# Input tile loads split into two halves with their own semaphores, the second tile's load moved into the preamble, and the scalar engine's load wait dropped

A Trainium2 kernel in raw Bass, reviewed for correctness before it was run.

## The reference

~~~python
import numpy as np
import jax
import jax.numpy as jnp
def _softmax(x, axis=-1):
    return jax.nn.softmax(x, axis=axis)
def _gelu(x):
    return jax.nn.gelu(x, approximate=True)
def _silu(x):
    return jax.nn.silu(x)
def _sigmoid(x):
    return jax.nn.sigmoid(x)
def _layernorm(x, axis=-1, eps=1e-05):
    m = jnp.mean(x, axis=axis, keepdims=True)
    v = jnp.var(x, axis=axis, keepdims=True)
    return (x - m) / jnp.sqrt(v + eps)
def _scatter_add(tgt, idx, src, axis=0):
    return tgt.at[idx].add(src)
def _segment_sum(src, seg, n):
    return jax.ops.segment_sum(src, seg, n)
kernel_name = 'mk_rec_standalone_d1_rec_r8_745814'
def setup_inputs(seed: int=0):
    np.random.seed(seed)
    _w = jnp.asarray
    def _rec_inputs():
        import jax
        import jax.numpy as jnp
        _rk = jax.random.key(seed)
        r_x0 = -0.000292821 + 1.00034 * jax.random.normal(jax.random.fold_in(_rk, 1), (512, 32, 64), jnp.float32)
        return r_x0
    r_x0 = _rec_inputs()
    def _L0_rec_setup():
        import jax, jax.numpy as jnp
        import numpy as np
        B, M, D = (256, 32, 64)
        SIZES = (128, 128, 128)
        def _cin(x0, Ws, bs):
            h = x0
            outs = []
            n = len(Ws)
            for i in range(n):
                H = h.shape[1]
                Wk = Ws[i].reshape(Ws[i].shape[0], H, M)
                xk = jax.nn.relu(jnp.einsum('bhd,bmd,ohm->bod', h, x0, Wk) + bs[i][None, :, None])
                if i != n - 1:
                    half = xk.shape[1] // 2
                    outs.append(xk[:, :half])
                    h = xk[:, half:]
                else:
                    outs.append(xk)
            return jnp.concatenate([o.sum(axis=-1) for o in outs], axis=1)
        key = jax.random.key(seed)
        ks = jax.random.split(key, 7)
        x0 = jax.random.normal(ks[0], (B, M, D), dtype=jnp.float32)
        inp = {'x0': x0}
        prev = M
        for i, s in enumerate(SIZES):
            inp[f'W{i + 1}'] = jax.random.normal(ks[1 + 2 * i], (s, prev * M), dtype=jnp.float32) * 0.05
            inp[f'b{i + 1}'] = jnp.zeros((s,), dtype=jnp.float32)
            prev = s // 2 if i != len(SIZES) - 1 else s
        return inp
    _L0_rec_all = _L0_rec_setup()
    _L0_rec_in = {k: v for k, v in _L0_rec_all.items() if k in ('W1', 'b1', 'W2', 'b2', 'W3', 'b3')}
    del _L0_rec_all
    return {'r_x0': r_x0, 'L0_rec_W1': _L0_rec_in['W1'], 'L0_rec_b1': _L0_rec_in['b1'], 'L0_rec_W2': _L0_rec_in['W2'], 'L0_rec_b2': _L0_rec_in['b2'], 'L0_rec_W3': _L0_rec_in['W3'], 'L0_rec_b3': _L0_rec_in['b3']}
def reference(r_x0, L0_rec_W1, L0_rec_b1, L0_rec_W2, L0_rec_b2, L0_rec_W3, L0_rec_b3):
    import jax
    import jax.numpy as jnp
    def _L0_rec_ref(x0, W1, b1, W2, b2, W3, b3):
        import jax, jax.numpy as jnp
        import numpy as np
        B, M, D = (256, 32, 64)
        SIZES = (128, 128, 128)
        def _cin(x0, Ws, bs):
            h = x0
            outs = []
            n = len(Ws)
            for i in range(n):
                H = h.shape[1]
                Wk = Ws[i].reshape(Ws[i].shape[0], H, M)
                xk = jax.nn.relu(jnp.einsum('bhd,bmd,ohm->bod', h, x0, Wk) + bs[i][None, :, None])
                if i != n - 1:
                    half = xk.shape[1] // 2
                    outs.append(xk[:, :half])
                    h = xk[:, half:]
                else:
                    outs.append(xk)
            return jnp.concatenate([o.sum(axis=-1) for o in outs], axis=1)
        return _cin(x0, (W1, W2, W3), (b1, b2, b3))
    y = _L0_rec_ref(r_x0, L0_rec_W1, L0_rec_b1, L0_rec_W2, L0_rec_b2, L0_rec_W3, L0_rec_b3)
    return y
_drawn_inputs = setup_inputs
def setup_inputs(seed=0):
    import zlib
    import numpy as np
    out = dict(_drawn_inputs(seed))
    spreads = {'L0_rec_b1': (0.0, 0.34), 'L0_rec_b2': (0.0, 0.398), 'L0_rec_b3': (0.0, 0.358)}
    factors = {}
    for name, (base, spread) in spreads.items():
        noise = np.random.default_rng([zlib.crc32(name.encode()), seed]).standard_normal(out[name].shape)
        drawn = base * np.exp(spread * noise) if base else spread * noise
        out[name] = jnp.asarray(drawn.astype(out[name].dtype))
    for name, factor in factors.items():
        out[name] = (out[name] * factor).astype(out[name].dtype)
    return out
~~~

## The kernel before

This version passed the check below.

~~~python
import concourse.bass as bass
from concourse import mybir
from contextlib import ExitStack
import numpy as np
B, M, D = 512, 32, 64
HID, OUT = 64, 128
TOK = B * D
T = 512
BT = T // D
TILES = TOK // T
BLK = 32
NB = 128 // BLK
XC = M // NB
C1 = 5
SUMMED = range(1, 13)
C23 = 2 * XC
G = 4
JG = G // 2
Q = C23 // G
PLAIN = 2
SPLIT = [0, 1, 3]
BY_POOL = {1: [0, 1], 2: [0, 3]}
BY_DVE = {1: [3], 2: [1]}
XSLOTS, WSLOTS, SSLOTS = 4, 2, 3
XP_SLOT = [0, 1, 2, 0, 1, 2, 0, 1]
FIRST, LAST = 4, TILES
ADDS = {
    "wide": (1, 1, 1),
    "split": (0, len(SPLIT), len(SPLIT)),
    "pool": (0, len(BY_POOL[1]), len(BY_POOL[2])),
    "dve": (0, len(BY_DVE[1]), len(BY_DVE[2])),
    "xp": (0, Q, Q),
}
def shift_rows():
    p = np.arange(128)
    s = NB * np.arange(XC)[None, :] + (p // BLK)[:, None]
    return (p % BLK)[:, None], ((p % BLK)[:, None] + s) % M
class Step:
    def __init__(self, i, at):
        self.i, self.at = i, at
        self.in_loop = not isinstance(i, int)
    def earlier(self, steps):
        return Step(self.i - steps, self.at - steps)
    def has(self, layer):
        return self.in_loop or 0 <= self.at - layer < TILES
    def tile(self, layer):
        return self.i - layer
    def before(self, what):
        adds = ADDS[what]
        if self.in_loop:
            per, less = sum(adds), sum(n * layer for layer, n in enumerate(adds))
            return self.i * per - less, self.at * per - less
        n = sum(adds[layer] * (0 <= k - layer < TILES) for k in range(self.at) for layer in range(3))
        return n, n
    def number(self, what, layer, k):
        k += sum(ADDS[what][below] for below in range(layer) if self.has(below))
        n, at = self.before(what)
        return n + k, at + k
def cin_kernel(nc, xpad, w1, w1t, w2, w3, bias, ident_in, out):
    f32, f32r = mybir.dt.float32, mybir.dt.float32r
    ALU, ACT, AX = mybir.AluOpType, mybir.ActivationFunctionType, mybir.AxisListType
    NS = len(SPLIT)
    ctx = ExitStack()
    with ctx:
        def sb(name, shape, dt=f32):
            return ctx.enter_context(nc.sbuf_tensor(name, shape, dt))
        def sem(name):
            return ctx.enter_context(nc.semaphore(name))
        W1 = sb("W1", [128, C1, OUT])
        WF = sb("WF", [128, 2, G, OUT])
        WH = sb("WH", [128, 2, NS, G, OUT], f32r)
        WL = sb("WL", [128, 2, NS, G, OUT], f32r)
        bias_sb = sb("bias_sb", [128, 3])
        ident = sb("ident", [128, 128])
        X = sb("X", [128, XSLOTS, XC, T])
        XD = sb("XD", [128, 2, T])
        H = [sb("H2", [128, 1, 2, T]), sb("H3", [128, 2, 2, T])]
        ZW = sb("ZW", [128, WSLOTS, G, T])
        ZN = sb("ZN", [128, T])
        ZS = sb("ZS", [128, SSLOTS, G, T])
        ZH = sb("ZH", [128, SSLOTS, G, T], f32r)
        ZL = sb("ZL", [128, SSLOTS, G, T], f32r)
        SUMS = sb("SUMS", [128, 3, B])
        W1T = ZW[:, 0, :, 0:OUT]
        WS = ZS[:, 0:2, 0:NS, :].rearrange("p w n (g o) -> p w n g o", g=G)
        OUTS = XD[:, :, :].rearrange("p a (b c) -> p (a b) c", b=2)
        ACC = [ctx.enter_context(nc.psum_tensor(f"ACC{n}", [128, T], f32)) for n in range(2)]
        XP = ctx.enter_context(nc.psum_tensor("XP", [128, 3, JG, T], f32))
        TR = [XP[:, n // JG, n % JG, :] for n in range(B // 128)]
        w1_loaded, w1t_loaded = sem("w1_loaded"), sem("w1t_loaded")
        ws_loaded = [sem("ws_loaded2"), sem("ws_loaded3")]
        wf_loaded = [sem("wf_loaded2"), sem("wf_loaded3")]
        small_loaded = sem("small_loaded")
        w1_summed, w_high, w_low = sem("w1_summed"), sem("w_high"), sem("w_low")
        x_loaded = [sem(f"x_loaded{n}") for n in range(XSLOTS)]
        xd_loaded = [sem(f"xd_loaded{n}") for n in range(2)]
        xp_ready = sem("xp_ready")
        wide_ready, wide_used = sem("wide_ready"), sem("wide_used")
        narrow_ready, narrow_used = sem("narrow_ready"), sem("narrow_used")
        prod_ready, high_ready = sem("prod_ready"), sem("high_ready")
        low_by_pool, low_by_dve = sem("low_by_pool"), sem("low_by_dve")
        split_used = sem("split_used")
        relu_done = [sem(f"relu_done{n}") for n in range(3)]
        summed = sem("summed")
        h_copied = [[sem("h_copied2")], [sem("h_copied3_0"), sem("h_copied3_1")]]
        tr_done, outs_ready, stored = sem("tr_done"), sem("outs_ready"), sem("stored")
        block = ctx.enter_context(nc.Block())
        def wait_product(engine, step, layer, q):
            if q == PLAIN:
                engine.wait_ge(wide_ready, step.number("wide", layer, 0)[0] + 1)
            else:
                engine.wait_ge(prod_ready, step.number("split", layer, SPLIT.index(q))[0] + 1)
        def wait_low(engine, step, layer, q):
            if q in BY_POOL[layer]:
                engine.wait_ge(low_by_pool, step.number("pool", layer, BY_POOL[layer].index(q))[0] + 1)
            else:
                engine.wait_ge(low_by_dve, step.number("dve", layer, BY_DVE[layer].index(q))[0] + 1)
        def wait_split_free(engine, step, layer, q):
            n, at = step.number("split", layer, SPLIT.index(q))
            if at >= SSLOTS:
                engine.wait_ge(split_used, n - SSLOTS + 1)
        def last_user(step, layer, key, same):
            users = [(step.earlier(back), l, k) for back in range(4) for l in (2, 1, 0) for k in reversed(range(Q))
                     if step.at >= back and step.earlier(back).has(l) and (back or (l, k) < (layer, key))]
            return next((u for u in users if same(*u)), None)
        def acc_of(step, layer):
            return (step.at + layer) % 2
        def steps(engine, body):
            for i in range(FIRST):
                body(Step(i, i))
            with engine.Fori(FIRST, LAST - XSLOTS + 1, XSLOTS) as i:
                for u in range(XSLOTS):
                    body(Step(i + u, FIRST + u))
            for i in range(LAST, TILES + 3):
                body(Step(i, i))
        @block.sync
        def _(sp):
            def load_x(t, at):
                slot = at % XSLOTS
                for k in range(NB):
                    src = bass.AP(xpad.tensor, k * TOK + t * T, [[TOK, BLK], [NB * TOK, XC], [1, T]])
                    sp.dma_start(X[BLK * k:BLK * k + BLK, slot, :, :], src).then_inc(x_loaded[slot], 16)
            def load_xd(t, at):
                for k in range(NB):
                    src = bass.AP(xpad.tensor, t * T, [[TOK, BLK], [1, T]])
                    sp.dma_start(XD[BLK * k:BLK * k + BLK, at % 2, :], src).then_inc(xd_loaded[at % 2], 16)
            def copy_hidden(step, layer):
                slots = h_copied[layer]
                slot = (step.at - layer) % len(slots)
                sp.wait_ge(relu_done[layer], step.tile(layer) + 1)
                lay0, lay1 = H[layer][:, slot, 0, :], H[layer][:, slot, 1, :]
                src = HID if layer == 0 else 0
                sp.dma_start(lay0[HID - src:2 * HID - src, :], lay0[src:src + HID, :]).then_inc(slots[slot], 16)
                for p in range(0, 128, BLK):
                    half = src + (BLK if p % HID == 0 else 0)
                    sp.dma_start(lay1[p:p + BLK, :], lay0[half:half + BLK, :]).then_inc(slots[slot], 16)
            sp.dma_start(W1[:, :, :], w1).then_inc(w1_loaded, 16)
            sp.dma_start(W1T, w1t).then_inc(w1t_loaded, 16)
            load_xd(0, 0)
            load_x(0, 0)
            sp.dma_start(bias_sb[:, :], bias).then_inc(small_loaded, 16)
            sp.dma_start(ident[:, :], ident_in).then_inc(small_loaded, 16)
            for w, wd in enumerate((w2, w3)):
                for n, q in enumerate(SPLIT):
                    sp.dma_start(WS[:, w, n, :, :], wd[:, G * q:G * q + G, :]).then_inc(ws_loaded[w], 16)
                sp.dma_start(WF[:, w, :, :], wd[:, G * PLAIN:G * PLAIN + G, :]).then_inc(wf_loaded[w], 16)
            def body(step):
                if step.in_loop or step.at + 1 < TILES:
                    if step.at >= 1:
                        sp.wait_ge(narrow_ready, step.i)
                        if step.at >= 3:
                            sp.wait_ge(xp_ready, step.before("xp")[0])
                    load_xd(step.i + 1, step.at + 1)
                    load_x(step.i + 1, step.at + 1)
                for layer in (0, 1):
                    if step.has(layer):
                        copy_hidden(step, layer)
            steps(sp, body)
            for n in range(B // 128):
                sp.wait_ge(outs_ready, n + 1)
                sp.dma_start(out[128 * n:128 * n + 128, :], OUTS[:, n, :]).then_inc(stored, 16)
            sp.wait_ge(stored, 16 * (B // 128))
        @block.vector
        def _(dve):
            dve.wait_ge(w1_loaded, 16)
            dve.wait_ge(w1t_loaded, 16)
            for p0, p1, j0, j1 in ((32, 64, 0, 1), (64, 128, 0, 1), (0, 128, 1, 3), (0, 32, 3, 4)):
                w = W1[p0:p1, j0:j1, :]
                nc.vector.tensor_tensor(w, w, W1T[p0:p1, j0:j1, :], ALU.add).then_inc(w1_summed, 1)
            dve.wait_ge(w1_summed, 4)
            def wide_slot(step, layer):
                n, at = step.number("wide", layer, 0)
                if at >= WSLOTS:
                    dve.wait_ge(wide_used, n - WSLOTS + 1)
                return ZW[:, at % WSLOTS, :, :]
            def layer1(step):
                t, at = step.tile(0), step.at
                dve.wait_ge(xd_loaded[at % 2], 16 * NB * (t // 2 + 1))
                dve.wait_ge(x_loaded[at % XSLOTS], 16 * NB * (t // XSLOTS + 1))
                x, xd = X[:, at % XSLOTS, :, :], XD[:, at % 2, :]
                p, c = xd.ap
                four = bass.AP(xd.tensor, xd.offset, [list(p), [0, G], list(c)])
                nc.vector.tensor_tensor(wide_slot(step, 0), four, x[:, 0:G, :], ALU.mult).then_inc(wide_ready, 1)
                if at >= 1:
                    dve.wait_ge(narrow_used, t)
                nc.vector.tensor_tensor(ZN[:, :], xd, x[:, G, :], ALU.mult).then_inc(narrow_ready, 1)
            def product(step, layer, q):
                t, at, slots = step.tile(layer), step.at - layer, h_copied[layer - 1]
                if q == 0:
                    dve.wait_ge(slots[at % len(slots)], 16 * (1 + NB) * (t // len(slots) + 1))
                dve.wait_ge(xp_ready, step.number("xp", layer, q)[0] + 1)
                h, x = H[layer - 1][:, at % len(slots), :, :], XP[:, XP_SLOT[Q * (layer - 1) + q], :, :]
                p, a, c = h.ap
                h = bass.AP(h.tensor, h.offset, [list(p), list(a), [0, JG], list(c)])
                p, j, c = x.ap
                x = bass.AP(x.tensor, x.offset, [list(p), [0, 2], list(j), list(c)])
                if q == PLAIN:
                    to, done = wide_slot(step, layer), wide_ready
                else:
                    at = step.number("split", layer, SPLIT.index(q))[1]
                    if at >= SSLOTS:
                        before = last_user(step, layer, q, lambda s, l, k: l and k in SPLIT
                                           and (at - s.number("split", l, SPLIT.index(k))[1]) % SSLOTS == 0)
                        wait_low(dve, *before)
                    to, done = ZS[:, at % SSLOTS, :, :], prod_ready
                to = to.rearrange("p (a j) t -> p a j t", a=2)
                nc.vector.tensor_tensor(to, h, x, ALU.mult).then_inc(done, 1)
            def low(step, layer, q):
                n, at = step.number("split", layer, SPLIT.index(q))
                wait_split_free(dve, step, layer, q)
                dve.wait_ge(high_ready, n + 1)
                nc.vector.tensor_tensor(ZL[:, at % SSLOTS, :, :], ZS[:, at % SSLOTS, :, :], ZH[:, at % SSLOTS, :, :],
                                        ALU.subtract).then_inc(low_by_dve, 1)
            def sums(step):
                dve.wait_ge(relu_done[2], step.tile(3) + 1)
                acc = ACC[acc_of(step.earlier(1), 2)][:, :]
                nc.vector.reduce_sum(SUMS[:, 2, bass.ds(BT * step.tile(3), BT)], acc.rearrange("p (b d) -> p b d", d=D),
                                     AX.X).then_inc(summed, 1)
            def gather(n):
                dve.wait_ge(tr_done, n + 1)
                tr, o = TR[n], OUTS[:, n, :]
                nc.vector.tensor_copy(o[:, 0:HID], tr[:, 0:HID])
                nc.vector.tensor_copy(o[:, HID:2 * HID], tr[:, OUT + HID:2 * OUT])
                nc.vector.tensor_copy(o[:, OUT:2 * OUT], tr[:, 2 * OUT:3 * OUT]).then_inc(outs_ready, 1)
            def body(step):
                if not step.in_loop and step.at == 1:
                    for w in range(2):
                        dve.wait_ge(w_high, w + 1)
                        nc.vector.tensor_tensor(WL[:, w, :, :, :], WS[:, w, :, :, :], WH[:, w, :, :, :],
                                                ALU.subtract).then_inc(w_low, 1)
                    dve.wait_ge(w_low, 2)
                if step.has(0):
                    layer1(step)
                for q in (0, 1, 2) if step.has(1) else ():
                    product(step, 1, q)
                if step.has(3) and step.has(1):
                    sums(step)
                if step.has(1):
                    product(step, 1, 3)
                if step.has(2):
                    product(step, 2, 0)
                if step.has(1):
                    low(step, 1, 3)
                if step.has(2):
                    for q in (1, 2, 3):
                        product(step, 2, q)
                    low(step, 2, 1)
                if step.has(3) and not step.has(1):
                    if not step.has(2):
                        for n in range(B // 128 - 1):
                            gather(n)
                    sums(step)
            steps(dve, body)
            gather(B // 128 - 1)
        @block.gpsimd
        def _(pool):
            def body(step):
                for layer in (1, 2):
                    for q in BY_POOL[layer] if step.has(layer) else ():
                        n, at = step.number("split", layer, SPLIT.index(q))
                        wait_split_free(pool, step, layer, q)
                        pool.wait_ge(high_ready, n + 1)
                        nc.gpsimd.tensor_tensor(ZL[:, at % SSLOTS, :, :], ZS[:, at % SSLOTS, :, :],
                                                ZH[:, at % SSLOTS, :, :], ALU.subtract).then_inc(low_by_pool, 1)
            steps(pool, body)
        @block.scalar
        def _(act):
            for w in range(2):
                act.wait_ge(ws_loaded[w], 16 * NS)
                nc.scalar.activation(WH[:, w, :, :, :], WS[:, w, :, :, :], ACT.Copy).then_inc(w_high, 1)
            act.wait_ge(small_loaded, 32)
            def copy_x(step, layer, q):
                slot, t = XP_SLOT[Q * (layer - 1) + q], step.tile(layer)
                before = last_user(step, layer, q, lambda s, l, k: l and XP_SLOT[Q * (l - 1) + k] == slot)
                if before:
                    wait_product(act, *before)
                if q == 0:
                    act.wait_ge(x_loaded[(step.at - layer) % XSLOTS], 16 * NB * (t // XSLOTS + 1))
                nc.scalar.activation(XP[:, slot, :, :], X[:, (step.at - layer) % XSLOTS, JG * q:JG * q + JG, :],
                                     ACT.Copy).then_inc(xp_ready, 1)
            def high(step, layer, q):
                n, at = step.number("split", layer, SPLIT.index(q))
                wait_split_free(act, step, layer, q)
                act.wait_ge(prod_ready, n + 1)
                nc.scalar.activation(ZH[:, at % SSLOTS, :, :], ZS[:, at % SSLOTS, :, :], ACT.Copy).then_inc(high_ready, 1)
            def relu_hidden(step, layer):
                slot = (step.at - layer) % len(h_copied[layer])
                acc, to = ACC[acc_of(step, layer)], H[layer][:, slot, 0, :]
                for b in range(BT):
                    last = nc.scalar.activation(to[:, D * b:D * b + D], acc[:, D * b:D * b + D], ACT.Relu,
                                                bias=bias_sb[:, layer:layer + 1],
                                                accum_out=SUMS[:, layer, bass.ds(BT * step.tile(layer) + b, 1)])
                last.then_inc(relu_done[layer], 1)
            def relu_last(step):
                act.wait_ge(split_used, step.before("split")[0])
                acc = ACC[acc_of(step.earlier(1), 2)][:, :]
                nc.scalar.activation(acc, acc, ACT.Relu, bias=bias_sb[:, 2:3]).then_inc(relu_done[2], 1)
            def relu_second(step):
                act.wait_ge(split_used, step.number("split", 1, NS - 1)[0] + 1)
                if step.at >= 3:
                    wait_product(act, step.earlier(1), 2, Q - 1)
                relu_hidden(step, 1)
            def body(step):
                if step.has(1):
                    for q in (0, 1, 2):
                        copy_x(step, 1, q)
                if not step.in_loop and step.at == 2:
                    relu_second(step.earlier(1))
                if step.has(1):
                    high(step, 1, 0)
                    copy_x(step, 1, 3)
                if step.has(3) and step.has(1):
                    relu_last(step)
                if step.has(1):
                    high(step, 1, 1)
                for q in (0, 1) if step.has(2) else ():
                    copy_x(step, 2, q)
                if step.has(1):
                    high(step, 1, 3)
                if step.has(0):
                    act.wait_ge(narrow_used, step.tile(0) + 1)
                    if step.has(1):
                        wait_product(act, step, 1, Q - 1)
                    relu_hidden(step, 0)
                if step.has(2):
                    copy_x(step, 2, 2)
                    high(step, 2, 0)
                    copy_x(step, 2, 3)
                    high(step, 2, 1)
                if step.has(1) and step.at >= 2:
                    relu_second(step)
                if step.has(2):
                    high(step, 2, 3)
                if step.has(3) and not step.has(1):
                    relu_last(step)
            steps(act, body)
        @block.tensor
        def _(pe):
            def free_acc(step, layer):
                before = last_user(step, layer, 0, lambda s, l, k: acc_of(s, l) == acc_of(step, layer))
                if before:
                    s, l, _ = before
                    pe.wait_ge(summed if l == 2 else relu_done[l], s.tile(l) + 1)
                return ACC[acc_of(step, layer)]
            def layer1(step):
                acc = free_acc(step, 0)
                if not step.in_loop and step.at == 0:
                    pe.wait_ge(w1_summed, 4)
                n, at = step.number("wide", 0, 0)
                pe.wait_ge(wide_ready, n + 1)
                for g in range(G):
                    last = nc.tensor.matmul(acc[:, :], W1[:, g, :], ZW[:, at % WSLOTS, g, :], start=(g == 0), stop=False)
                last.then_inc(wide_used, 1)
                pe.wait_ge(narrow_ready, step.tile(0) + 1)
                nc.tensor.matmul(acc[:, :], W1[:, G, :], ZN[:, :], start=False, stop=True).then_inc(narrow_used, 1)
            def plain(step, layer, acc):
                n, at = step.number("wide", layer, 0)
                pe.wait_ge(wide_ready, n + 1)
                for g in range(G):
                    last = nc.tensor.matmul(acc[:, :], WF[:, layer - 1, g, :], ZW[:, at % WSLOTS, g, :],
                                            start=(g == 0), stop=False)
                last.then_inc(wide_used, 1)
            def split(step, layer, acc, q):
                k = SPLIT.index(q)
                n, at = step.number("split", layer, k)
                wh, wl = WH[:, layer - 1, k, :, :], WL[:, layer - 1, k, :, :]
                pe.wait_ge(high_ready, n + 1)
                for part in (wl, wh):
                    for g in range(G):
                        nc.tensor.matmul(acc[:, :], part[:, g, :], ZH[:, at % SSLOTS, g, :], start=False, stop=False)
                wait_low(pe, step, layer, q)
                for g in range(G):
                    last = nc.tensor.matmul(acc[:, :], wh[:, g, :], ZL[:, at % SSLOTS, g, :],
                                            start=False, stop=(q == SPLIT[-1] and g == G - 1))
                last.then_inc(split_used, 1)
            def turn(n):
                if n == 0:
                    pe.wait_ge(small_loaded, 32)
                    for layer in (0, 1):
                        pe.wait_ge(relu_done[layer], TILES)
                    pe.wait_ge(summed, 128 * (B // 128 - 1) // BT)
                for layer in range(3):
                    last = nc.tensor.transpose(TR[n][:, OUT * layer:OUT * layer + OUT],
                                               SUMS[:, layer, 128 * n:128 * n + 128], ident[:, :])
                last.then_inc(tr_done, 1)
            def body(step):
                if step.has(0):
                    layer1(step)
                for layer in (1, 2):
                    if not step.has(layer):
                        continue
                    acc = free_acc(step, layer)
                    if not step.in_loop and step.at == layer:
                        pe.wait_ge(wf_loaded[layer - 1], 16)
                        pe.wait_ge(w_low, layer)
                    plain(step, layer, acc)
                    for q in SPLIT:
                        if not step.in_loop and step.at == TILES + 1 and q == SPLIT[-1]:
                            pe.wait_ge(prod_ready, step.number("split", 2, NS - 1)[0] + 1)
                            for n in range(B // 128 - 1):
                                turn(n)
                        split(step, layer, acc, q)
            steps(pe, body)
            pe.wait_ge(summed, TILES)
            turn(B // 128 - 1)
def kernel(**inputs):
    import concourse.bacc as bacc
    from concourse.bass_utils import run_bass_kernel_spmd
    f = {k: np.asarray(v) for k, v in inputs.items()}
    hrow, xrow = shift_rows()
    x = f["r_x0"].transpose(1, 0, 2).reshape(M, TOK)
    xpad = np.concatenate([x, x], axis=0)
    w = f["L0_rec_W1"].reshape(OUT, M, M)
    w1 = w[:, hrow, xrow[:, :C1]].transpose(1, 2, 0)
    w1t = w[:, xrow[:, :G], hrow].transpose(1, 2, 0)
    upper_first = np.r_[HID:OUT, 0:HID]
    def arranged(w, order):
        w = w.reshape(OUT, HID, M)[order]
        half = (np.arange(128) // BLK)[:, None] % 2
        chunks = [w[:, BLK * ((half + lay) % 2) + hrow, xrow[:, j:j + JG]] for j in range(0, XC, JG) for lay in (0, 1)]
        return np.concatenate(chunks, axis=2).transpose(1, 2, 0)
    arrays = {
        "xpad": xpad, "w1": w1, "w1t": w1t,
        "w2": arranged(f["L0_rec_W2"], upper_first), "w3": arranged(f["L0_rec_W3"], np.arange(OUT)),
        "bias": np.stack([f["L0_rec_b1"], f["L0_rec_b2"][upper_first], f["L0_rec_b3"]], axis=1),
        "ident": np.eye(128, dtype=x.dtype),
    }
    arrays = {"in_" + k: np.ascontiguousarray(v) for k, v in arrays.items()}
    nc = bacc.Bacc("TRN2", target_bir_lowering=False, num_devices=1)
    args = [nc.dram_tensor(k, v.shape, mybir.dt.from_np(v.dtype), kind="ExternalInput").ap() for k, v in arrays.items()]
    args.append(nc.dram_tensor("out", (B, 2 * OUT), mybir.dt.float32, kind="ExternalOutput").ap())
    cin_kernel(nc, *args)
    return run_bass_kernel_spmd(nc, [arrays], core_ids=[0]).results[0]["out"]
~~~

## The change

Each X tile is now loaded in two halves of four shifts, each half with its own semaphore per slot. The vector engine can then start the wide layer-1 product once the first four shifts have landed, and waits for the rest only before the narrow product. Tile 1 is queued in the preamble ahead of the third layer's weights, so that its load does not wait behind them. The scalar engine's wait on the tile load is removed, because its wait on `narrow_used` one step earlier already covers it.

~~~diff
--- before.py
+++ after.py
@@ -91,9 +91,9 @@
         ws_loaded = [sem("ws_loaded2"), sem("ws_loaded3")]
         wf_loaded = [sem("wf_loaded2"), sem("wf_loaded3")]
         small_loaded = sem("small_loaded")
         w1_summed, w_high, w_low = sem("w1_summed"), sem("w_high"), sem("w_low")
-        x_loaded = [sem(f"x_loaded{n}") for n in range(XSLOTS)]
+        x_loaded = [[sem(f"x_loaded{n}_{half}") for half in range(2)] for n in range(XSLOTS)]
         xd_loaded = [sem(f"xd_loaded{n}") for n in range(2)]
         xp_ready = sem("xp_ready")
         wide_ready, wide_used = sem("wide_ready"), sem("wide_used")
         narrow_ready, narrow_used = sem("narrow_ready"), sem("narrow_used")
@@ -104,8 +104,10 @@
         summed = sem("summed")
         h_copied = [[sem("h_copied2")], [sem("h_copied3_0"), sem("h_copied3_1")]]
         tr_done, outs_ready, stored = sem("tr_done"), sem("outs_ready"), sem("stored")
         block = ctx.enter_context(nc.Block())
+        def wait_x(engine, step, layer, half):
+            engine.wait_ge(x_loaded[(step.at - layer) % XSLOTS][half], 16 * NB * (step.tile(layer) // XSLOTS + 1))
         def wait_product(engine, step, layer, q):
             if q == PLAIN:
                 engine.wait_ge(wide_ready, step.number("wide", layer, 0)[0] + 1)
             else:
@@ -136,11 +138,14 @@
         @block.sync
         def _(sp):
             def load_x(t, at):
                 slot = at % XSLOTS
-                for k in range(NB):
-                    src = bass.AP(xpad.tensor, k * TOK + t * T, [[TOK, BLK], [NB * TOK, XC], [1, T]])
-                    sp.dma_start(X[BLK * k:BLK * k + BLK, slot, :, :], src).then_inc(x_loaded[slot], 16)
+                for half in range(2):
+                    for k in range(NB):
+                        row = k + NB * G * half
+                        src = bass.AP(xpad.tensor, row * TOK + t * T, [[TOK, BLK], [NB * TOK, G], [1, T]])
+                        sp.dma_start(X[BLK * k:BLK * k + BLK, slot, G * half:G * half + G, :], src)\
+                            .then_inc(x_loaded[slot][half], 16)
             def load_xd(t, at):
                 for k in range(NB):
                     src = bass.AP(xpad.tensor, t * T, [[TOK, BLK], [1, T]])
                     sp.dma_start(XD[BLK * k:BLK * k + BLK, at % 2, :], src).then_inc(xd_loaded[at % 2], 16)
@@ -163,14 +168,16 @@
             for w, wd in enumerate((w2, w3)):
                 for n, q in enumerate(SPLIT):
                     sp.dma_start(WS[:, w, n, :, :], wd[:, G * q:G * q + G, :]).then_inc(ws_loaded[w], 16)
                 sp.dma_start(WF[:, w, :, :], wd[:, G * PLAIN:G * PLAIN + G, :]).then_inc(wf_loaded[w], 16)
+                if w == 0:
+                    load_xd(1, 1)
+                    load_x(1, 1)
             def body(step):
-                if step.in_loop or step.at + 1 < TILES:
-                    if step.at >= 1:
-                        sp.wait_ge(narrow_ready, step.i)
-                        if step.at >= 3:
-                            sp.wait_ge(xp_ready, step.before("xp")[0])
+                if step.in_loop or 1 <= step.at < TILES - 1:
+                    sp.wait_ge(narrow_ready, step.i)
+                    if step.at >= 3:
+                        sp.wait_ge(xp_ready, step.before("xp")[0])
                     load_xd(step.i + 1, step.at + 1)
                     load_x(step.i + 1, step.at + 1)
                 for layer in (0, 1):
                     if step.has(layer):
@@ -195,13 +202,14 @@
                 return ZW[:, at % WSLOTS, :, :]
             def layer1(step):
                 t, at = step.tile(0), step.at
                 dve.wait_ge(xd_loaded[at % 2], 16 * NB * (t // 2 + 1))
-                dve.wait_ge(x_loaded[at % XSLOTS], 16 * NB * (t // XSLOTS + 1))
+                wait_x(dve, step, 0, 0)
                 x, xd = X[:, at % XSLOTS, :, :], XD[:, at % 2, :]
                 p, c = xd.ap
                 four = bass.AP(xd.tensor, xd.offset, [list(p), [0, G], list(c)])
                 nc.vector.tensor_tensor(wide_slot(step, 0), four, x[:, 0:G, :], ALU.mult).then_inc(wide_ready, 1)
+                wait_x(dve, step, 0, 1)
                 if at >= 1:
                     dve.wait_ge(narrow_used, t)
                 nc.vector.tensor_tensor(ZN[:, :], xd, x[:, G, :], ALU.mult).then_inc(narrow_ready, 1)
             def product(step, layer, q):
@@ -289,14 +297,12 @@
                 act.wait_ge(ws_loaded[w], 16 * NS)
                 nc.scalar.activation(WH[:, w, :, :, :], WS[:, w, :, :, :], ACT.Copy).then_inc(w_high, 1)
             act.wait_ge(small_loaded, 32)
             def copy_x(step, layer, q):
-                slot, t = XP_SLOT[Q * (layer - 1) + q], step.tile(layer)
+                slot = XP_SLOT[Q * (layer - 1) + q]
                 before = last_user(step, layer, q, lambda s, l, k: l and XP_SLOT[Q * (l - 1) + k] == slot)
                 if before:
                     wait_product(act, *before)
-                if q == 0:
-                    act.wait_ge(x_loaded[(step.at - layer) % XSLOTS], 16 * NB * (t // XSLOTS + 1))
                 nc.scalar.activation(XP[:, slot, :, :], X[:, (step.at - layer) % XSLOTS, JG * q:JG * q + JG, :],
                                      ACT.Copy).then_inc(xp_ready, 1)
             def high(step, layer, q):
                 n, at = step.number("split", layer, SPLIT.index(q))
~~~

## The check

The check is the build for the chip, then a run in the instruction-level simulator with its race detector on. The run must end, and the outputs must be finite and agree with the reference within bounds. The ways it can end:

A. it passes
B. a data race: two accesses to the same memory (SBUF, PSUM or DRAM) that nothing orders, a PSUM bank conflict among them
C. a semaphore race: a wait that different increments can meet, or an increment or clear that is not ordered with a wait and can change what the wait sees
D. deadlock or hang: instructions wait on each other for ever, whether the build finds the cycle, the simulator stops, or the run times out
E. NaN or inf turns up in an output or on the way
F. wrong values: finite, but they differ from the reference by more than the check allows
G. a read of memory that was never written or still holds another tile's data, or an access out of bounds
H. the build refuses the kernel: no space, an operand or instruction that the hardware rules do not allow, or a check of the builder such as low-precision accumulation
I. the chip stops the program with an error

## The review, before the run

**Removed wait in `copy_x` (riskiest edit).** ACT reads `X[:, (step.at - layer) % XSLOTS, ...]` with no load wait of its own, so the order must come through other engines.
- At step i, layer 1 copies tile i-1. At step i-1 ACT ran `act.wait_ge(narrow_used, step.tile(0) + 1)`, which is narrow_used >= i.
- That increment is PE's narrow matmul for tile i-1, issued after `pe.wait_ge(narrow_ready, step.tile(0) + 1)`.
- DVE raises `narrow_ready` for that tile after `wait_x(dve, step, 0, 0)` and `wait_x(dve, step, 0, 1)`. The chain is both DMA halves, DVE, PE, ACT.
- First case: step 1 copies tile 0. No `before` user exists for XP slots 0 to 2, but ACT passed narrow_used >= 1 in step 0.
- Tail: step 64 copies tile 63, and step 63 waited for 64. Layer 2 copies the tile a step later still.

All four `q` are covered, including q = 2 and 3, which read the second half.

**Half-load addressing.** The old source row for partition 32k+p and shift j was k + p + 4j. The new base is `row = k + NB * G * half` = k + 16·half, plus p + 4g. With j = 4·half + g this is the same row. Destination `G * half:G * half + G` covers 0..3 and 4..7, all of XC = 8. Both sides have shape [32, 4, 512].

**Bounds.** The loop's last step is i = 63, which still loads the unused tile 64. Its largest row is 3 + 16 + 31 + 12 = 62, and the offset of 64·T adds one row, giving 63 of 64. The access is in bounds, as before.

**Semaphore counts.** Each half of a slot gets four DMAs of 16 per tile. The wait is `16 * NB * (step.tile(layer) // XSLOTS + 1)`, so 64 for tile 0 and 128 for tile 4. Each wait needs every increment issued so far. The next load into slot (i+1)%4 is issued only after `sp.wait_ge(narrow_ready, step.i)`, which puts both DVE waits for tile i-3 in the past. No increment can satisfy the wrong wait.

**Which half is read.** The wide product reads `x[:, 0:G, :]`, only half 0. The narrow product reads `x[:, G, :]`, in half 1, after its wait.

**Reuse of X slots.** Tile i+1 overwrites tile i-3, last read by ACT at step i-1. `sp.wait_ge(xp_ready, step.before("xp")[0])` covers every copy before step i. At step 3 it gives 12: four copies from step 1 and eight from step 2. The loop form gives 8i - 12, which agrees.

**Reuse of XD.** Tile i+1 replaces tile i-1, whose narrow product is counted by narrow_ready >= i. The wide product precedes it on DVE.

**Preamble move.** Tile 1 goes to fresh X slot 1 and XD slot 1. The old step 0 issued it without a wait too. The new condition `1 <= step.at < TILES - 1` loads tiles 2, 3 and 4 in steps 1 to 3, so no tile is loaded twice or skipped. Tail steps load nothing, as before.

**Aliases.** `WS` in ZS and `W1T` in ZW keep their waits on `w_high`, `w_low` and `w1_summed`. OUTS shares XD with the extra tile-64 load. No wait names that load, but it keeps its place in the SP queue before the last hidden copies, as in the passing version.

**Deadlock.** SP's preamble has no waits, and DVE's two waits depend only on DMAs already issued or released by the previous narrow product. The removed ACT wait can only loosen progress.

**Build and numerics.** There are four more semaphores, about 40 in all, against the 256 on the core, of which some are reserved. `t` is no longer needed in `copy_x`. The symbolic wait expression has the old form. Values and accumulation order are unchanged.

Least trust: the transitive order that replaces ACT's load wait. Traced at the first, steady and last steps, it holds.

Chances: A 94%, B 2%, C 1%, D 1%, E 0.3%, F 0.5%, G 0.4%, H 0.7%, I 0.1%.

Forecast: A

## The result

The version passed the check.

## Why

The version passes because every edit leaves the order that each access needs in place, either by its own wait or by a chain of other engines' waits; the one order given up, the wide product after the second half, is not needed, since that product reads only `x[:, 0:G, :]`.

**The dropped wait in `copy_x`.** ACT now reads X with no load wait of its own.
- At step i, layer 1 reads tile i-1. At step i-1 ACT had already run `act.wait_ge(narrow_used, step.tile(0) + 1)`, that is narrow_used >= i.
- PE raises `narrow_used` for tile i-1 only after `pe.wait_ge(narrow_ready, step.tile(0) + 1)`.
- DVE raises `narrow_ready` for that tile after `wait_x(dve, step, 0, 0)` and `wait_x(dve, step, 0, 1)`.

Layer 2 reads the same tile one step later. Step 1 is covered by step 0's wait for 1, and step 64 by step 63's wait for 64.

The chain covers X[4:8] only because `wait_x(dve, step, 0, 1)` stands before the narrow product. Without that line, the product into `ZN` could read the second half while its DMAs are in flight.

**Two semaphores per slot.** Each half gets NB = 4 DMAs of 16, so 64 per tile, and `16 * NB * (step.tile(layer) // XSLOTS + 1)` asks for all 64. A shared semaphore with a wait for 64 out of 128 could be met by increments from either half. The DMA page of the Trainium skill describes this mixing for DMAs in flight on one semaphore.

The slot's next increments are held back too. Tile i+1 is issued after `sp.wait_ge(narrow_ready, step.i)`, which implies that DVE has passed both waits for tile i-3.

**Reuse of X.** `sp.wait_ge(xp_ready, step.before("xp")[0])` is 12 at step 3: four copies from step 1 and eight from step 2. Tile 4 then replaces tile 0, whose last ACT read was in step 2. This wait covers ACT's layer-2 reads of tile 0 in step 2, of which `narrow_ready` says nothing.

**Addresses.** The old source row was k + p + 4j. The new one is k + 16·half + p + 4g, from `row = k + NB * G * half`, and j = 4·half + g makes them equal. Writing `k + G * half` would have put shifts 1 to 4 in the second half and given finite, wrong values.

The unused tile 64, loaded by step 63, reaches row 62 plus one row of offset. That is row 63 of 64, so it is in bounds.

**The moved load.** Tile 1 is issued once in the preamble, and `1 <= step.at < TILES - 1` starts the body's loads at tile 2. With the old condition left in place, step 0 would have loaded tile 1 a second time. Both loads would write the same bytes and count on the same semaphores, and tile 5's waits would see surplus increments. The weight waits use separate semaphores for each `w`, so the new place in the queue changes no count.

**What the evidence does not settle.** One version before and one after were run, and both passed. No run takes out the narrow product's `wait_x` or merges the semaphores, so the failures described above are not run. No timing is shown, so whether the split or the early load saves time is not run.

## On a chip

`OUTS` overlaps the XD slot that takes the unused tile 64, and no wait names that load. By the page "DMA: Bandwidth & Descriptors", the later hidden copies can stand in for it, because a semaphore increment lands after all earlier writes of its SDMA engine and these 32- and 64-partition transfers should use all 16 engines. That is an inference from the page and the code, shared with the earlier version and not run on a chip, and neither is any gain in speed.

## The review in hindsight

The forecast was right. The deciding step was the first item: it took the removed ACT load wait as the main risk and followed `narrow_used` back through PE, `narrow_ready` and both `wait_x` calls to the DMAs. It then tested the first, steady and last steps. The row arithmetic and the value 12 for `xp_ready` at step 3 closed the next two doubts with numbers.

One argument is thin. For `OUTS` over the tile-64 load, the review rests on "it keeps its place in the SP queue before the last hidden copies, as in the passing version." Place in a queue alone does not order completion of DMAs. The missing link is that DVE waits for those hidden copies through `h_copied` in steps 64 and 65, ahead of the gathers, and that both transfers spread over all 16 engines. The conclusion stands, and the code there is unchanged.

The deadlock item is also incomplete. From step 1 on, SP issues a tile's load after the earlier steps' `relu_done` waits as well, and from step 3 after `xp_ready`, so the load is not released by a narrow product alone. Those waits are unchanged.

## What to carry to other kernels

When a wait is removed because another engine's wait covers it, write out the whole chain back to the producer, and check that it covers every part of the buffer and the first and last trips. When a load is split so that a consumer can start early, give each part of each buffer slot its own semaphore, since the increments of DMAs in flight on a shared one cannot be told apart. When one load of a loop is moved ahead of it, check that the loop's condition then skips exactly that load.
